# Rest-list pipeline moved one tile ahead: sort, choose, list, place and fill schedule across Vector, Scalar and Tensor engines, with a second start-up list bank

A Trainium2 kernel in raw Bass, reviewed for correctness before it was run.

## The reference

~~~python
import numpy as np
import jax
import jax.numpy as jnp
def _softmax(x, axis=-1):
    return jax.nn.softmax(x, axis=axis)
def _gelu(x):
    return jax.nn.gelu(x, approximate=True)
def _silu(x):
    return jax.nn.silu(x)
def _sigmoid(x):
    return jax.nn.sigmoid(x)
def _layernorm(x, axis=-1, eps=1e-05):
    m = jnp.mean(x, axis=axis, keepdims=True)
    v = jnp.var(x, axis=axis, keepdims=True)
    return (x - m) / jnp.sqrt(v + eps)
def _scatter_add(tgt, idx, src, axis=0):
    return tgt.at[idx].add(src)
def _segment_sum(src, seg, n):
    return jax.ops.segment_sum(src, seg, n)
kernel_name = 'mk_rec_standalone_d1_rec_r8_a6f00c'
def setup_inputs(seed: int=0):
    np.random.seed(seed)
    _w = jnp.asarray
    def _rec_inputs():
        import jax
        import jax.numpy as jnp
        _rk = jax.random.key(seed)
        r_sequence_ids = jax.random.randint(jax.random.fold_in(_rk, 1), (1024, 200), 35, 109962, jnp.int32)
        return r_sequence_ids
    r_sequence_ids = _rec_inputs()
    def _L0_rec_setup():
        import jax, jax.numpy as jnp
        import numpy as np
        N_ITEMS = 12500
        HIDDEN = 512
        BATCH = 64
        SEQ = 200
        key = jax.random.key(seed)
        k1, k2, k3 = jax.random.split(key, 3)
        sequence_ids = jax.random.randint(k1, (BATCH, SEQ), 0, 13750, dtype=jnp.int64 if jax.config.jax_enable_x64 else jnp.int32)
        emb_table = jax.random.normal(k2, (N_ITEMS, HIDDEN), dtype=jnp.float32) * 0.02
        proj_w = jax.random.normal(k3, (HIDDEN, N_ITEMS), dtype=jnp.float32) * 0.02
        proj_b = jnp.zeros((N_ITEMS,), dtype=jnp.float32)
        return {'sequence_ids': sequence_ids, 'emb_table': emb_table, 'proj_w': proj_w, 'proj_b': proj_b}
    _L0_rec_all = _L0_rec_setup()
    _L0_rec_in = {k: v for k, v in _L0_rec_all.items() if k in ('emb_table', 'proj_w', 'proj_b')}
    del _L0_rec_all
    return {'r_sequence_ids': r_sequence_ids, 'L0_rec_emb_table': _L0_rec_in['emb_table'], 'L0_rec_proj_w': _L0_rec_in['proj_w'], 'L0_rec_proj_b': _L0_rec_in['proj_b']}
def reference(r_sequence_ids, L0_rec_emb_table, L0_rec_proj_w, L0_rec_proj_b):
    import jax
    import jax.numpy as jnp
    def _L0_rec_ref(sequence_ids, emb_table, proj_w, proj_b):
        import jax, jax.numpy as jnp
        import numpy as np
        N_ITEMS = 12500
        HIDDEN = 512
        BATCH = 64
        SEQ = 200
        valid = sequence_ids < emb_table.shape[0]
        safe_ids = jnp.where(valid, sequence_ids, 0)
        seq_emb = emb_table[safe_ids]
        seq_emb = seq_emb * valid[..., None].astype(seq_emb.dtype)
        denom = jnp.maximum(valid.sum(axis=1, keepdims=True).astype(seq_emb.dtype), 1.0)
        user_repr = seq_emb.sum(axis=1) / denom
        logits = user_repr @ proj_w + proj_b
        return logits
    y = _L0_rec_ref(r_sequence_ids, L0_rec_emb_table, L0_rec_proj_w, L0_rec_proj_b)
    return y
_drawn_inputs = setup_inputs
def setup_inputs(seed=0):
    import zlib
    import numpy as np
    out = dict(_drawn_inputs(seed))
    spreads = {'L0_rec_proj_b': (0.0, 0.1)}
    factors = {'L0_rec_emb_table': 2.918, 'L0_rec_proj_w': 2.914}
    for name, (base, spread) in spreads.items():
        noise = np.random.default_rng([zlib.crc32(name.encode()), seed]).standard_normal(out[name].shape)
        drawn = base * np.exp(spread * noise) if base else spread * noise
        out[name] = jnp.asarray(drawn.astype(out[name].dtype))
    for name, factor in factors.items():
        out[name] = (out[name] * factor).astype(out[name].dtype)
    return out
~~~

## The kernel before

This version passed the check below.

~~~python
import concourse.bass as bass
from concourse import mybir
from contextlib import ExitStack
def mean_embedding_projection(nc, ids, table, proj, bias, out, FAST=26,
                              JOIN=(0, 10, 14, 17, 20, 22, 24, 26)):
    F32, F32R, BF16 = mybir.dt.float32, mybir.dt.float32r, mybir.dt.bfloat16
    I32, U32 = mybir.dt.int32, mybir.dt.uint32
    ALU, ACT, AX = mybir.AluOpType, mybir.ActivationFunctionType, mybir.AxisListType
    P = 128
    USERS, SEQ = ids.shape
    ITEMS, HID = table.shape
    TILES = USERS // P
    K = HID // P
    TOP = 8
    BW = 500
    NB = ITEMS // BW
    BACK = 1
    TURNS = TOP // BACK
    ROUNDS = 5
    SORTED = ROUNDS * TOP
    REST = SORTED - FAST
    REST_AT = 14
    LISTED = -(-FAST // TOP) * TOP
    RAW, SPLIT, BIAS, ROWS, PLACED, BANKS = 2, 5, 4, 12, 2, 6
    CH = 2
    ON_PE, DIAGS = ((0, FAST), (18, FAST), (24, FAST)), 4
    RAW_MORE, MORE_LOADS = 2, 16
    EARLY_TILES, EARLY_MORE = 5, 0
    PART_AT = (0, 32, 64)
    BIAS_ROWS = PART_AT[-1] + NB
    COLS = FAST * TILES
    GROUP, STAGE = 2, 6
    AGAIN = LISTED - FAST
    MORE = -(-(SEQ - FAST) // TOP)
    KEY_OPS = 4
    SORT_OPS = KEY_OPS + 2 * ROUNDS
    SORT_NEXT, SELECT_NEXT = (1, 5, 9, 13, 17), 19
    TURN_AHEAD, MEAN_AHEAD, REST_AHEAD, SUM_AHEAD = 1, 3, 3, 3
    RAW_AT, PARTS_AT = 2, 3
    VALUES, PLACE, TOTALS, BEFORE = P, P + REST, 2 * P, 2 * P + 2 * TILES
    assert NB * BW == ITEMS and FAST % CH == 0 and ROWS % CH == 0 and STAGE * GROUP * BW >= TILES * SEQ
    assert len(SORT_NEXT) == ROUNDS and PLACE < TOTALS
    assert NB <= PART_AT[1] and BIAS_ROWS <= P
    start = [max(0, q - (SPLIT - 1)) if t else 0 for t, q in enumerate(JOIN)]
    LOADS = start[-1] + NB
    steps = []
    for q in range(LOADS):
        for t in range(1, TILES):
            if JOIN[t] == q:
                steps += [(x, t, 1) for x in range(start[t], q)]
        here = [t for t in range(TILES) if JOIN[t] <= q < start[t] + NB]
        steps.append((q, here[0], len(here)))
    units = [(q, first + m) for q, first, n in steps for m in range(n)]
    UNITS = len(units)
    assert UNITS == TILES * NB
    first_unit = [min(r for r, (x, _) in enumerate(units) if x == q) for q in range(LOADS)]
    last_unit = [max(r for r, (x, _) in enumerate(units) if x == q) for q in range(LOADS)]
    joined = [min(r for r, (_, x) in enumerate(units) if x == t) for t in range(TILES)]
    stores, at = [], 0
    for q, first, n in steps:
        for m in range(0, n, GROUP):
            stores.append((at + m, q, first + m, min(GROUP, n - m)))
        at += n
    EARLY = joined[EARLY_TILES] + EARLY_MORE
    assert all(not r < EARLY < r + n for r, _, _, n in stores)
    late = sorted({q for q, _ in units[EARLY:]})
    late_first = [min(r for r, (x, _) in enumerate(units) if x == q and r >= EARLY) for q in late]
    late_last = [max(r for r, (x, _) in enumerate(units) if x == q) for q in late]
    pe_columns = [range(*ON_PE[t]) if t < len(ON_PE) else range(0) for t in range(TILES)]
    by_pe = [j in pe_columns[t] for t in range(TILES) for j in range(FAST)]
    nth = [sum(by_pe[x] == by_pe[c] for x in range(c)) for c in range(COLS)]
    dve_last = [max((c for c in range(FAST * t, FAST * (t + 1)) if not by_pe[c]), default=None) for t in range(TILES)]
    assert all(at % CH == 0 for pair in ON_PE for at in pair)
    def column_due(c):
        t, j = divmod(c, FAST)
        if by_pe[c]:
            return joined[t] - 2 - (FAST - 1 - j) // 3
        begin, end = joined[t - 1] - 2 if t > 1 else 0, joined[t] - SUM_AHEAD
        return begin + (end - begin) * j // (dve_last[t] - FAST * t)
    raw_slot = [q % (RAW + RAW_MORE) if q < MORE_LOADS else q % RAW for q in range(LOADS)]
    raw_turn = [sum(raw_slot[x] == raw_slot[q] for x in range(q + 1)) for q in range(LOADS)]
    raw_last = [max((x for x in range(q) if raw_slot[x] == raw_slot[q]), default=None) for q in range(LOADS)]
    assert MORE_LOADS < JOIN[TILES // 2]
    split_due = [None] * SPLIT + [min(last_unit[q - SPLIT] + 1, first_unit[q] - 1) for q in range(SPLIT, LOADS)]
    w_view = proj.rearrange("(k p) n -> p k n", p=P)
    out_view = out.rearrange("(m p) n -> p m n", p=P)
    ids_view = ids.rearrange("(m p) s -> p m s", p=P)
    bias_view = bias.rearrange("(b n) -> b n", n=BW)
    ctx = ExitStack()
    with ctx:
        def sb(name, shape, dt):
            return ctx.enter_context(nc.sbuf_tensor(name, shape, dt))
        def sem(name):
            return ctx.enter_context(nc.semaphore(name))
        ids_sb = sb("ids_sb", [P, TILES, SEQ], I32)
        shift = sb("shift", [P, SEQ], F32)
        key = sb("key", [P, SEQ], F32)
        top = sb("top", [P, TILES, SORTED], F32)
        index = sb("index", [P, TILES, SORTED], U32)
        count = sb("count", [P, TILES], F32)
        count1 = sb("count1", [P, TILES], F32)
        inv_count = sb("inv_count", [P, TILES], F32)
        limit = sb("limit", [P, MORE], I32)
        ones = sb("ones", [P, 1], F32)
        zero = sb("zero", [P, 1], F32)
        hit = sb("hit", [1, TILES, MORE], F32)
        rounds_f = sb("rounds_f", [1, 2 * TILES], F32)
        need = sb("need", [1, 2 * TILES], I32)
        many = sb("many", [P, 2 * TILES], BF16)
        fits = sb("fits", [P, TILES], F32)
        misses = sb("misses", [P, TILES], F32)
        rest = sb("rest", [P, TILES], BF16)
        before = sb("before", [P, TILES], F32)
        through = sb("through", [P, TILES], F32)
        ones_b = sb("ones_b", [P, P], BF16)
        earlier = sb("earlier", [P, P], BF16)
        slot_col = sb("slot_col", [P, 1], I32)
        slots = sb("slots", [P, P], F32)
        own_slot = sb("own_slot", [P, 1], F32)
        select = sb("select", [P, P], F32)
        mask = sb("mask", [P, TILES, FAST], F32)
        diag = sb("diag", [P, DIAGS, P], F32)
        pick = sb("pick", [BIAS_ROWS, NB], BF16)
        placed = sb("placed", [P, PLACED, P], F32)
        rank = sb("rank", [P, 1], F32)
        chosen = sb("chosen", [P, REST], F32)
        value = sb("value", [P, 1], F32)
        rest_index = sb("rest_index", [P, TILES], U32)
        rest_rows = sb("rest_rows", [P, HID], F32)
        rest_mean = sb("rest_mean", [P, HID], F32)
        rows = sb("rows", [P, ROWS, HID], F32)
        mean = sb("mean", [P, HID], F32)
        ident = sb("ident", [P, P], F32)
        with ExitStack() as over_means:
            raw_more = []
            for part in ("hi", "lo"):
                over_means.enter_context(nc.sbuf_tensor(f"before_raw_{part}", [P, TILES // 2, K * P], F32))
                raw_more.append(over_means.enter_context(nc.sbuf_tensor(f"raw_at_{part}", [P, K, BW], F32)))
                over_means.enter_context(nc.sbuf_tensor(f"behind_raw_{part}", [P, TILES // 2 * K * P - K * BW], F32))
        mean_hi = sb("mean_hi", [P, TILES, K * P], F32R)
        mean_lo = sb("mean_lo", [P, TILES, K * P], F32R)
        fb_key = sb("fb_key", [P, SEQ + AGAIN], F32)
        fb_top = sb("fb_top", [P, TOP], F32)
        fb_index = sb("fb_index", [P, TOP], U32)
        fb_rows = sb("fb_rows", [P, BACK, HID], F32)
        w_raw = sb("w_raw", [P, RAW, K, BW], F32)
        with ExitStack() as over_halves:
            last_halves = []
            for part in ("hi", "lo"):
                over_halves.enter_context(nc.sbuf_tensor(f"before_diags_{part}", [P, SPLIT - 1, K, BW], F32))
                last_halves.append(over_halves.enter_context(nc.sbuf_tensor(f"diags_at_{part}", [P, K * BW], F32)))
        w_hi = sb("w_hi", [P, SPLIT, K, BW], F32R)
        w_lo = sb("w_lo", [P, SPLIT, K, BW], F32R)
        bias_sb = sb("bias_sb", [P, BIAS, BW], F32)
        stage = sb("stage", [P, STAGE, GROUP, BW], F32)
        slot_row = diag[:, 0].bitcast(I32)
        first_diags = [half[:, P * i:P * (i + 1)] for half in last_halves for i in range(K * BW // P)]
        start_area = stage[:].rearrange("p g m n -> p (g m n)")
        valid = start_area[:, 0:TILES * SEQ].rearrange("p (t s) -> p t s", t=TILES)
        over = start_area[:, TILES * SEQ:TILES * (SEQ + MORE)].rearrange("p (t r) -> p t r", t=TILES)
        bias_raw = bias_sb[0:BIAS_ROWS, RAW_AT]
        bias_parts = bias_sb[0:BIAS_ROWS, PARTS_AT].bitcast(BF16)[:, 0:BW]
        acc = ctx.enter_context(nc.psum_tensor("acc", [P, BANKS, 512], F32))
        turned = ctx.enter_context(nc.psum_tensor("turned", [P, K * P], F32))
        sums = ctx.enter_context(nc.psum_tensor("sums", [P, HID], F32))
        overs = sums[0:1]
        first_list = acc[:, BANKS - 1]
        s_ids0 = sem("first_ids_loaded")
        s_ids = sem("ids_loaded")
        s_const = sem("constants_set")
        s_ident = sem("identity_built")
        s_sort = sem("sort_steps")
        s_index = sem("index_ready")
        s_totals = sem("totals_summed")
        s_before = sem("places_summed")
        s_select = sem("select_steps")
        s_listed = sem("rests_listed")
        s_placed = sem("places_ready")
        s_slot = sem("slot_steps")
        s_rest_index = sem("rest_index_ready")
        s_rest_zeroed = sem("rest_rows_zeroed")
        s_rest_rows = sem("rest_rows_gathered")
        s_rest = sem("rests_summed")
        s_rest_mean = sem("rest_means_ready")
        s_count = sem("count_steps")
        s_overs = sem("overs_summed")
        s_need = sem("needs_ready")
        s_zeroed = sem("rows_zeroed")
        s_rows = [sem(f"rows_gathered{i}") for i in range(ROWS)]
        s_added = sem("columns_added_by_tensor")
        s_summed = sem("columns_summed")
        s_cleared = sem("sums_cleared")
        s_mean = sem("means_ready")
        s_turned = sem("means_turned")
        s_mean_hi = sem("mean_hi_ready")
        s_mean_lo = sem("mean_lo_ready")
        s_fb = [sem(f"branch_steps{t}") for t in range(TILES)]
        s_fb_go = sem("branch_index_ready")
        s_fb_rows = sem("branch_rows_gathered")
        s_pool_passed = sem("pool_passed")
        s_dve_passed = sem("dve_passed")
        s_raw = [sem(f"w_loaded{i}") for i in range(RAW + RAW_MORE)]
        s_bias = [sem(f"bias_loaded{i}") for i in range(BIAS)]
        s_w_hi = sem("w_hi_ready")
        s_w_lo = sem("w_lo_ready")
        s_product = sem("products_done")
        s_moved_early = sem("banks_freed_early")
        s_moved = sem("banks_freed")
        s_masks = sem("masks_ready")
        s_diag = sem("diagonals_ready")
        s_bias_zero = sem("bias_rows_zeroed")
        s_bias_raw = sem("bias_rows_loaded")
        s_bias_hi = sem("bias_high_ready")
        s_bias_parts = sem("bias_split_steps")
        s_pick = sem("pick_steps")
        s_stored = [sem(f"stored{i}") for i in range(STAGE)]
        block = ctx.enter_context(nc.Block())
        def further(engine, t):
            return engine.value_load(need[0:1, t + TILES:t + TILES + 1], min_val=0, max_val=MORE)
        def further_before(engine, t):
            return engine.value_load(need[0:1, t:t + 1], min_val=0, max_val=MORE * TILES)
        def wait_moved(engine, n):
            if n <= EARLY:
                engine.wait_ge(s_moved_early, n)
            else:
                engine.wait_ge(s_moved, n - EARLY)
        def wait_used(engine, c):
            engine.wait_ge(s_added if by_pe[c] else s_summed, nth[c] + 1)
        def raw(q):
            return w_raw[:, raw_slot[q]] if raw_slot[q] < RAW else raw_more[raw_slot[q] - RAW][:]
        def diagonal_of(c):
            return first_diags[c] if c < FAST else diag[:, nth[c] % DIAGS]
        def list_of(t):
            return turned if t else first_list
        @block.sync
        def _(sp):
            def load_w(q):
                if raw_last[q] is not None:
                    sp.wait_ge(s_w_lo, raw_last[q] + 1)
                sp.dma_start(raw(q), w_view[:, :, bass.ts(q % NB, BW)]).then_inc(s_raw[raw_slot[q]], 16)
            def load_bias(i):
                if i == PARTS_AT:
                    sp.wait_ge(s_product, EARLY)
                elif i >= BIAS:
                    sp.wait_ge(s_moved, late_last[i - BIAS] + 1 - EARLY)
                sp.dma_start(bias_sb[:, i % BIAS], bias_view[late[i] % NB:late[i] % NB + 1].to_broadcast([P, BW])).then_inc(
                    s_bias[i % BIAS], 16)
            def store(g):
                r, q, first, n = stores[g]
                wait_moved(sp, r + n)
                sp.dma_start(out_view[:, first:first + n, bass.ts(q % NB, BW)],
                             stage[:, g % STAGE, 0:n]).then_inc(s_stored[g % STAGE], 16)
            sp.dma_start(ids_sb[:, 0], ids_view[:, 0]).then_inc(s_ids0, 16)
            sp.dma_start(ids_sb[:, 1:], ids_view[:, 1:]).then_inc(s_ids, 16)
            for q in range(RAW):
                load_w(q)
            sp.wait_ge(s_bias_zero, 1)
            for at in PART_AT:
                sp.dma_start(bias_raw[at:at + NB], bias_view).then_inc(s_bias_raw, 16)
            first_loads = [q for q in range(LOADS) if raw_last[q] is None or raw_last[q] < SPLIT]
            for q in first_loads[RAW:]:
                load_w(q)
            sp.wait_ge(s_bias_parts, 3)
            for r in range(UNITS):
                for g in range(len(stores)):
                    if stores[g][0] + stores[g][3] - 1 == r:
                        store(g)
                for q in range(len(first_loads), LOADS):
                    if split_due[raw_last[q]] == r:
                        load_w(q)
                for i in range(len(late)):
                    if r == (joined[EARLY_TILES - 1] if i < PARTS_AT else EARLY if i == PARTS_AT else late_last[i - BIAS]):
                        load_bias(i)
            for i in range(STAGE):
                sp.wait_ge(s_stored[i], 16 * len(range(i, len(stores), STAGE)))
        @block.gpsimd
        def _(pool):
            def alone():
                pool.sem_inc(s_pool_passed, 1)
            pool.memset(ident[:], 0.0).then_inc(s_ident, 1)
            pool.wait_ge(s_ident, 1)
            pool.affine_select(out=ident[:], in_=ident[:], compare_op=ALU.not_equal, fill=1.0, base=0,
                               pattern=[[-1, P]], channel_multiplier=1).then_inc(s_ident, 1)
            pool.iota(limit[:], pattern=[[TOP, MORE]], base=FAST, channel_multiplier=0).then_inc(s_ident, 1)
            pool.iota(slot_row, pattern=[[1, P]], base=0, channel_multiplier=0).then_inc(s_ident, 1)
            pool.iota(slot_col[:], pattern=[[1, 1]], base=0, channel_multiplier=1).then_inc(s_ident, 1)
            pool.memset(ones_b[:], 1.0).then_inc(s_ident, 1)
            pool.wait_ge(s_ident, 6)
            pool.affine_select(out=earlier[:], in_=ones_b[:], compare_op=ALU.is_ge, fill=0.0, base=-1,
                               pattern=[[1, P]], channel_multiplier=-1).then_inc(s_ident, 1)
            def gather(dst, column):
                return pool.indirect_dma_start(
                    out=dst, out_offset=None, in_=table,
                    in_offset=bass.IndirectOffsetOnAxis(ap=column, axis=0),
                    bounds_check=ITEMS - 1, oob_is_err=False)
            for t in range(TILES):
                for j in range(FAST):
                    c = FAST * t + j
                    if j == REST_AT:
                        pool.wait_ge(s_rest_index, t + 1)
                        if t:
                            pool.wait_ge(s_rest, t)
                        else:
                            pool.wait_ge(s_rest_zeroed, 1)
                        alone()
                        gather(rest_rows[:], rest_index[:, t:t + 1]).then_inc(s_rest_rows, 16)
                    if j % TOP == 0:
                        pool.wait_ge(s_index, ROUNDS * t + j // TOP + 1)
                    if c % CH == 0:
                        if c < ROWS:
                            pool.wait_ge(s_zeroed, c // CH + 1)
                        else:
                            wait_used(pool, c - ROWS + CH - 1)
                        alone()
                    elif j % TOP == 0:
                        alone()
                    gather(rows[:, c % ROWS], index[:, t, j:j + 1]).then_inc(s_rows[c % ROWS], 16)
                pool.wait_ge(s_need, 1)
                rounds = further(pool, t)
                with pool.If(rounds > 0):
                    rounds_before = further_before(pool, t)
                    with pool.Fori(0, rounds) as r:
                        for turn in range(TURNS):
                            pool.wait_ge(s_fb_go, TURNS * (rounds_before + r) + (turn + 1))
                            alone()
                            for c in range(BACK):
                                gather(fb_rows[:, c], fb_index[:, BACK * turn + c:BACK * turn + c + 1]).then_inc(
                                    s_fb_rows, 16)
        @block.scalar
        def _(act):
            def clear(g):
                nc.scalar.activation(rows[:, CH * g:CH * (g + 1)].rearrange("p c d -> p (c d)"),
                                     zero[:, 0:1].to_broadcast([P, CH * HID]), ACT.Copy).then_inc(s_zeroed, 1)
            def diagonal(c):
                if nth[c] >= len(pe_columns[0]) + DIAGS:
                    act.wait_ge(s_added, nth[c] - DIAGS + 1)
                t, j = divmod(c, FAST)
                nc.scalar.activation(diagonal_of(c), ident[:], ACT.Copy, scale=mask[:, t, j:j + 1]).then_inc(s_diag, 1)
            def move_out(r):
                g = max(x for x in range(len(stores)) if stores[x][0] <= r)
                if r == stores[g][0] and g >= STAGE:
                    act.wait_ge(s_stored[g % STAGE], 16 * (g // STAGE))
                act.wait_ge(s_product, r + 1)
                nc.scalar.activation(stage[:, g % STAGE, r - stores[g][0]], acc[:, r % BANKS, 0:BW],
                                     ACT.Copy).then_inc(s_moved_early, 1)
            def w_high(q):
                if q >= SPLIT:
                    act.wait_ge(s_product, last_unit[q - SPLIT] + 1)
                if q == SPLIT - 1:
                    act.wait_ge(s_added, len(pe_columns[0]))
                act.wait_ge(s_raw[raw_slot[q]], 16 * raw_turn[q])
                nc.scalar.activation(w_hi[:, q % SPLIT], raw(q), ACT.Copy).then_inc(s_w_hi, 1)
            def mean_high(t):
                act.wait_ge(s_turned, t + 1)
                if t == TILES // 2:
                    act.wait_ge(s_w_lo, MORE_LOADS)
                nc.scalar.activation(mean_hi[:, t], turned[:], ACT.Copy).then_inc(s_mean_hi, 1)
            def place(t):
                act.wait_ge(s_rest_index, t + 1)
                nc.scalar.activation(placed[:, t % PLACED], list_of(t)[:, 0:P], ACT.Copy).then_inc(s_placed, 1)
            def rest_share(t):
                if t < len(ON_PE):
                    act.wait_ge(s_added, sum(len(x) for x in pe_columns[0:t + 1]))
                act.wait_ge(s_rest, t + 1)
                nc.scalar.activation(rest_mean[:], turned[:], ACT.Copy,
                                     scale=inv_count[:, t:t + 1]).then_inc(s_rest_mean, 1)
            act.wait_ge(s_const, 1)
            for g in range(ROWS // CH):
                clear(g)
            nc.scalar.activation(rest_rows[:], zero[:, 0:1].to_broadcast([P, HID]), ACT.Copy).then_inc(s_rest_zeroed, 1)
            w_high(0)
            act.wait_ge(s_masks, 2)
            for c in pe_columns[0][0:8]:
                diagonal(c)
            act.wait_ge(s_bias_raw, 16 * len(PART_AT))
            nc.scalar.activation(bias_parts, bias_raw, ACT.Copy).then_inc(s_bias_hi, 1)
            for c in pe_columns[0][8:]:
                diagonal(c)
            place(0)
            w_high(1)
            w_high(2)
            w_high(3)
            rest_share(0)
            mean_high(0)
            w_high(4)
            for r in range(UNITS):
                if r in joined[:-1]:
                    place(joined.index(r) + 1)
                if r + TURN_AHEAD in joined[1:]:
                    mean_high(joined.index(r + TURN_AHEAD))
                for t in range(1, TILES):
                    if r + (2 if t < len(ON_PE) else REST_AHEAD) == joined[t]:
                        rest_share(t)
                for c in range(FAST, COLS):
                    if by_pe[c] and column_due(c) == r + 1:
                        diagonal(c)
                for q in range(SPLIT, LOADS):
                    if split_due[q] == r:
                        w_high(q)
                if r < EARLY:
                    move_out(r)
        @block.vector
        def _(dve):
            def alone():
                dve.sem_inc(s_dve_passed, 1)
            def keys(dst, t, step, at):
                dve.tensor_scalar(shift[:], ids_sb[:, t], 0.0, float(ITEMS), ALU.is_lt, ALU.mult).then_inc(step, 1)
                dve.wait_ge(step, at + 1)
                dve.tensor_tensor(dst, shift[:], ids_sb[:, t], ALU.add).then_inc(step, 1)
                dve.wait_ge(step, at + 2)
                dve.tensor_scalar(dst, dst, 0.0, -1.0, ALU.max, ALU.mult).then_inc(step, 1)
                dve.wait_ge(step, at + 3)
                dve.tensor_scalar(dst, dst, float(ITEMS), 0.0, ALU.add, ALU.max).then_inc(step, 1)
                dve.wait_ge(step, at + 4)
            def sort(t, r):
                at = SORT_OPS * t
                if r == 0:
                    keys(key[:], t, s_sort, at)
                eight = top[:, t, TOP * r:TOP * (r + 1)]
                dve.max(eight, key[:]).then_inc(s_sort, 1)
                dve.wait_ge(s_sort, at + KEY_OPS + 2 * r + 1)
                dve.tensor_scalar(index[:, t, TOP * r:TOP * (r + 1)], eight, -1.0, float(ITEMS),
                                  ALU.mult, ALU.add).then_inc(s_index, 1)
                dve.match_replace(key[:], eight, key[:], -1.0).then_inc(s_sort, 1)
                dve.wait_ge(s_sort, at + KEY_OPS + 2 * r + 2)
            def add_further(t):
                rounds = further(dve, t)
                with dve.If(rounds > 0):
                    rounds_before = further_before(dve, t)
                    keys(fb_key[:, 0:SEQ], t, s_fb[t], 0)
                    at = KEY_OPS
                    for r in range(LISTED // TOP):
                        dve.max(fb_top[:], fb_key[:, 0:SEQ]).then_inc(s_fb[t], 1)
                        dve.wait_ge(s_fb[t], at + 2 * r + 1)
                        dve.match_replace(fb_key[:, 0:SEQ], fb_top[:], fb_key[:, 0:SEQ], -1.0).then_inc(s_fb[t], 1)
                        dve.wait_ge(s_fb[t], at + 2 * r + 2)
                    at += 2 * (LISTED // TOP) + 1
                    dve.tensor_copy(fb_key[:, SEQ:], fb_top[:, TOP - AGAIN:]).then_inc(s_fb[t], 1)
                    dve.wait_ge(s_fb[t], at)
                    per_round = TOP + 2
                    with dve.Fori(0, rounds) as r:
                        step = per_round * r + at
                        dve.max(fb_top[:], fb_key[:]).then_inc(s_fb[t], 1)
                        dve.wait_ge(s_fb[t], step + 1)
                        alone()
                        dve.match_replace(fb_key[:], fb_top[:], fb_key[:], -1.0).then_inc(s_fb[t], 1)
                        dve.tensor_scalar(fb_index[:], fb_top[:], -1.0, float(ITEMS), ALU.mult, ALU.add)
                        for turn in range(TURNS):
                            dve.memset(fb_rows[:], 0.0).then_inc(s_fb_go, 1)
                            done = TURNS * (rounds_before + r) + (turn + 1)
                            dve.wait_ge(s_fb_rows, 16 * BACK * done)
                            for c in range(BACK):
                                dve.tensor_tensor(sums[:], sums[:], fb_rows[:, c], ALU.add).then_inc(s_fb[t], 1)
                                dve.wait_ge(s_fb[t], step + (2 + BACK * turn + c + 1))
                            alone()
            def add_column(c):
                t, j = divmod(c, FAST)
                dve.wait_ge(s_rows[c % ROWS], 16 * (c // ROWS + 1))
                if j == 0:
                    dve.wait_ge(s_mean, t)
                    dve.tensor_scalar(sums[:], rows[:, c % ROWS], mask[:, t, j:j + 1], None, ALU.mult).then_inc(s_summed, 1)
                else:
                    dve.wait_ge(s_summed, nth[c])
                    dve.scalar_tensor_tensor(sums[:], rows[:, c % ROWS], mask[:, t, j:j + 1], sums[:], ALU.mult,
                                             ALU.add).then_inc(s_summed, 1)
            def choose(t):
                if t:
                    dve.wait_ge(s_listed, t)
                dve.tensor_scalar(select[:], slots[:], through[:, t:t + 1], None, ALU.is_lt).then_inc(s_select, 1)
                dve.wait_ge(s_select, 2 * t + 1)
                dve.scalar_tensor_tensor(select[:], slots[:], before[:, t:t + 1], select[:], ALU.is_ge,
                                         ALU.mult).then_inc(s_select, 1)
            def fill_slots(t):
                dve.wait_ge(s_listed, t + 1)
                dve.tensor_scalar(rank[:], list_of(t)[:, PLACE:PLACE + 1], -1.0, own_slot[:], ALU.mult, ALU.add).then_inc(s_slot, 1)
                dve.wait_ge(s_slot, 3 * t + 1)
                dve.scalar_tensor_tensor(chosen[:], slots[:, 0:REST], rank[:], list_of(t)[:, VALUES:VALUES + REST],
                                         ALU.is_equal, ALU.mult).then_inc(s_slot, 1)
                dve.wait_ge(s_slot, 3 * t + 2)
                dve.tensor_reduce(value[:], chosen[:], AX.X, ALU.add).then_inc(s_slot, 1)
                dve.wait_ge(s_slot, 3 * t + 3)
                dve.tensor_scalar(rest_index[:, t:t + 1], value[:], -1.0, float(ITEMS),
                                  ALU.mult, ALU.add).then_inc(s_rest_index, 1)
            def sum_further(t):
                if t:
                    dve.wait_ge(s_summed, nth[dve_last[t]] + 1)
                else:
                    dve.memset(sums[:], 0.0).then_inc(s_cleared, 1)
                    dve.wait_ge(s_cleared, 1)
                add_further(t)
            def mean_of(t):
                if t:
                    dve.wait_ge(s_turned, t)
                dve.wait_ge(s_rest_mean, t + 1)
                dve.scalar_tensor_tensor(mean[:], sums[:], inv_count[:, t:t + 1], rest_mean[:], ALU.mult,
                                         ALU.add).then_inc(s_mean, 1)
            def mean_low(t):
                dve.wait_ge(s_mean_hi, t + 1)
                dve.tensor_tensor(mean_lo[:, t], turned[:], mean_hi[:, t].bitcast(F32), ALU.subtract).then_inc(
                    s_mean_lo, 1)
            def w_low(q):
                dve.wait_ge(s_w_hi, q + 1)
                half = K // 2
                dve.tensor_tensor(w_lo[:, q % SPLIT, 0:half], raw(q)[:, 0:half],
                                  w_hi[:, q % SPLIT, 0:half].bitcast(F32), ALU.subtract)
                dve.tensor_tensor(w_lo[:, q % SPLIT, half:], raw(q)[:, half:],
                                  w_hi[:, q % SPLIT, half:].bitcast(F32), ALU.subtract).then_inc(s_w_lo, 1)
            def move_out(r):
                q, _ = units[r]
                g = max(x for x in range(len(stores)) if stores[x][0] <= r)
                i = late.index(q)
                if r == late_first[i]:
                    dve.wait_ge(s_bias[i % BIAS], 16 * (i // BIAS + 1))
                if r == stores[g][0] and g >= STAGE:
                    dve.wait_ge(s_stored[g % STAGE], 16 * (g // STAGE))
                dve.wait_ge(s_product, r + 1)
                dve.tensor_tensor(stage[:, g % STAGE, r - stores[g][0]], acc[:, r % BANKS, 0:BW],
                                  bias_sb[:, i % BIAS], ALU.add).then_inc(s_moved, 1)
            dve.memset(zero[:], 0.0).then_inc(s_const, 1)
            dve.memset(ones[:], 1.0).then_inc(s_const, 1)
            dve.memset(bias_raw, 0.0).then_inc(s_bias_zero, 1)
            dve.wait_ge(s_ids0, 16)
            for r in range(ROUNDS):
                sort(0, r)
            dve.wait_ge(s_ids, 16)
            dve.tensor_scalar(valid, ids_sb[:], float(ITEMS), None, ALU.is_lt).then_inc(s_count, 1)
            dve.wait_ge(s_count, 1)
            dve.tensor_reduce(count[:], valid, AX.X, ALU.add).then_inc(s_count, 1)
            dve.wait_ge(s_count, 2)
            dve.tensor_scalar(many[:, 0:TILES], count[:], -float(FAST), 0.0, ALU.add, ALU.max).then_inc(s_count, 1)
            dve.tensor_scalar(many[:, TILES:], count[:], float(SORTED), None, ALU.is_gt).then_inc(s_count, 1)
            dve.tensor_scalar(count1[:], count[:], 1.0, None, ALU.max).then_inc(s_count, 1)
            dve.wait_ge(s_ident, 7)
            dve.tensor_tensor(over, count[:].rearrange("p (t o) -> p t o", o=1).to_broadcast([P, TILES, MORE]),
                              limit[:].rearrange("p (o r) -> p o r", o=1).to_broadcast([P, TILES, MORE]),
                              ALU.is_gt).then_inc(s_count, 1)
            dve.tensor_copy(slots[:], slot_row).then_inc(s_masks, 1)
            dve.wait_ge(s_masks, 1)
            dve.tensor_tensor(mask[:], count[:].rearrange("p (t o) -> p t o", o=1).to_broadcast([P, TILES, FAST]),
                              slots[:, 0:FAST].rearrange("p (o j) -> p o j", o=1).to_broadcast([P, TILES, FAST]),
                              ALU.is_gt).then_inc(s_masks, 1)
            dve.tensor_copy(own_slot[:], slot_col[:])
            dve.wait_ge(s_count, 5)
            dve.reciprocal(inv_count[:], count1[:]).then_inc(s_count, 1)
            dve.wait_ge(s_totals, 1)
            dve.tensor_scalar(misses[:], first_list[:, TOTALS + TILES:TOTALS + 2 * TILES], 0.5, None, ALU.is_lt).then_inc(s_count, 1)
            dve.wait_ge(s_count, 8)
            dve.scalar_tensor_tensor(fits[:], first_list[:, TOTALS:TOTALS + TILES], P + 0.5, misses[:], ALU.is_lt,
                                     ALU.mult).then_inc(s_count, 1)
            dve.wait_ge(s_count, 9)
            dve.tensor_tensor(rest[:], many[:, 0:TILES], fits[:], ALU.mult).then_inc(s_count, 1)
            dve.tensor_scalar(misses[:], fits[:], -1.0, 1.0, ALU.mult, ALU.add).then_inc(s_count, 1)
            dve.wait_ge(s_overs, 1)
            dve.tensor_scalar(hit[:].rearrange("o t r -> o (t r)"), overs[0:1, 0:TILES * MORE], 1.0, None,
                              ALU.min).then_inc(s_count, 1)
            dve.wait_ge(s_before, 1)
            dve.tensor_copy(before[:], first_list[:, BEFORE:BEFORE + TILES]).then_inc(s_count, 1)
            dve.wait_ge(s_count, 13)
            dve.tensor_tensor(through[:], before[:], rest[:], ALU.add).then_inc(s_count, 1)
            dve.wait_ge(s_count, 14)
            choose(0)
            dve.tensor_tensor(hit[:], hit[:], misses[0:1].rearrange("o (t r) -> o t r", r=1).to_broadcast([1, TILES, MORE]),
                              ALU.mult).then_inc(s_count, 1)
            fill_slots(0)
            low, lowest = (slice(at, at + NB) for at in PART_AT[1:])
            dve.tensor_tensor(pick[:], ident[0:BIAS_ROWS, 0:NB], ident[0:BIAS_ROWS, low], ALU.add).then_inc(s_pick, 1)
            dve.wait_ge(s_pick, 1)
            dve.tensor_tensor(pick[:], pick[:], ident[0:BIAS_ROWS, lowest], ALU.add).then_inc(s_pick, 1)
            dve.wait_ge(s_count, 15)
            dve.memset(rounds_f[:, 0:1], 0.0)
            for t in range(1, TILES):
                dve.tensor_reduce(rounds_f[:, t:t + 1], hit[:, 0:t].rearrange("o t r -> o (t r)"), AX.X, ALU.add)
            dve.tensor_reduce(rounds_f[:, TILES:], hit[:], AX.X, ALU.add).then_inc(s_count, 1)
            dve.wait_ge(s_count, 16)
            dve.tensor_copy(need[:], rounds_f[:]).then_inc(s_need, 1)
            dve.wait_ge(s_need, 1)
            for r in range(ROUNDS):
                sort(1, r)
            dve.wait_ge(s_bias_hi, 1)
            dve.tensor_tensor(bias_parts[low], bias_raw[low], bias_parts[low], ALU.subtract)
            dve.tensor_tensor(bias_raw[lowest], bias_raw[lowest], bias_parts[lowest], ALU.subtract).then_inc(s_bias_parts, 1)
            dve.wait_ge(s_bias_parts, 1)
            dve.tensor_copy(bias_parts[lowest], bias_raw[lowest]).then_inc(s_bias_parts, 1)
            dve.wait_ge(s_bias_parts, 2)
            dve.tensor_tensor(bias_parts[lowest], bias_raw[lowest], bias_parts[lowest], ALU.subtract).then_inc(
                s_bias_parts, 1)
            w_low(0)
            choose(1)
            w_low(1)
            sum_further(0)
            w_low(2)
            for r in range(ROUNDS):
                sort(2, r)
            mean_of(0)
            w_low(3)
            mean_low(0)
            for c in range(FAST, FAST + 4):
                add_column(c)
            fill_slots(1)
            w_low(4)
            for r in range(UNITS):
                if r >= EARLY:
                    move_out(r)
                if r and r in joined[:-1]:
                    fill_slots(joined.index(r) + 1)
                for q in range(SPLIT, LOADS):
                    if split_due[q] == r:
                        w_low(q)
                for t in range(1, len(ON_PE)):
                    if r + 2 == joined[t]:
                        mean_of(t)
                for c in range(FAST, COLS):
                    if not by_pe[c] and column_due(c) == r and c >= FAST + 4:
                        add_column(c)
                        t, j = divmod(c, FAST)
                        if 1 < t and t + 1 < TILES and j in SORT_NEXT:
                            sort(t + 1, SORT_NEXT.index(j))
                        if t + 1 < TILES and j == (SELECT_NEXT if t > 1 else 15):
                            choose(t + 1)
                for t in range(1, TILES):
                    if r + MEAN_AHEAD == joined[t]:
                        sum_further(t)
                        if t >= len(ON_PE):
                            mean_of(t)
                if r + TURN_AHEAD + 1 in joined[1:]:
                    mean_low(joined.index(r + TURN_AHEAD + 1))
        @block.tensor
        def _(pe):
            def turn(t):
                pe.wait_ge(s_mean, t + 1)
                if t:
                    pe.wait_ge(s_mean_lo, t)
                for k in range(K):
                    last = nc.tensor.transpose(turned[:, k * P:(k + 1) * P], mean[:, k * P:(k + 1) * P], ident[:])
                last.then_inc(s_turned, 1)
            def list_rest(t):
                pe.wait_ge(s_select, 2 * t + 2)
                if t:
                    pe.wait_ge(s_mean_lo, t)
                place_in = list_of(t)
                nc.tensor.transpose(place_in[:, 0:P], select[:], ident[:])
                nc.tensor.matmul(place_in[:, VALUES:VALUES + REST], select[:], top[:, t, FAST:SORTED], start=True, stop=True)
                nc.tensor.matmul(place_in[:, PLACE:PLACE + 1], select[:], before[:, t:t + 1],
                                 start=True, stop=True).then_inc(s_listed, 1)
            def sum_rest(t):
                pe.wait_ge(s_placed, t + 1)
                pe.wait_ge(s_rest_rows, 16 * (t + 1))
                nc.tensor.matmul(turned[:], placed[:, t % PLACED], rest_rows[:], start=t > 0,
                                 stop=t >= len(ON_PE)).then_inc(s_rest, 1)
            def sum_column(c):
                t, j = divmod(c, FAST)
                pe.wait_ge(s_rows[c % ROWS], 16 * (c // ROWS + 1))
                pe.wait_ge(s_diag, nth[c] + 1)
                nc.tensor.matmul(turned[:], diagonal_of(c), rows[:, c % ROWS], start=j == 0,
                                 stop=j == FAST - 1).then_inc(s_added, 1)
            pe.wait_ge(s_count, 6)
            pe.wait_ge(s_const, 2)
            pe.wait_ge(s_ident, 7)
            nc.tensor.matmul(first_list[:, TOTALS:TOTALS + 2 * TILES], ones_b[:], many[:], start=True, stop=True).then_inc(s_totals, 1)
            nc.tensor.matmul(overs[0:1, 0:TILES * MORE], ones[:], start_area[:, TILES * SEQ:TILES * (SEQ + MORE)],
                             start=True, stop=True).then_inc(s_overs, 1)
            pe.wait_ge(s_count, 10)
            nc.tensor.matmul(first_list[:, BEFORE:BEFORE + TILES], earlier[:], rest[:], start=True, stop=True).then_inc(s_before, 1)
            pe.wait_ge(s_count, 14)
            list_rest(0)
            for c in pe_columns[0]:
                if c == FAST - CH:
                    sum_rest(0)
                sum_column(c)
            turn(0)
            pe.wait_ge(s_bias_parts, 3)
            pe.wait_ge(s_pick, 2)
            for r in range(UNITS):
                for t in range(1, TILES):
                    if r == (column_due(FAST * t + ON_PE[t][0]) if t < len(ON_PE) else joined[t] - REST_AHEAD):
                        sum_rest(t)
                for c in range(FAST, COLS):
                    if by_pe[c] and column_due(c) == r:
                        sum_column(c)
                if r + TURN_AHEAD in joined[1:]:
                    turn(joined.index(r + TURN_AHEAD))
                q, t = units[r]
                if r == first_unit[q]:
                    pe.wait_ge(s_w_lo, q + 1)
                if r >= BANKS:
                    wait_moved(pe, r - BANKS + 1)
                bank = acc[:, r % BANKS, 0:BW]
                if r == joined[t]:
                    pe.wait_ge(s_mean_hi, t + 1)
                for part in range(3):
                    if r == joined[t] and part == 2:
                        pe.wait_ge(s_mean_lo, t + 1)
                    for k in range(K):
                        hi, lo = (x[:, t, k * P:(k + 1) * P] for x in (mean_hi, mean_lo))
                        high, low = (x[:, q % SPLIT, k] for x in (w_hi, w_lo))
                        first, second = ((hi, high), (hi, low), (lo, high))[part]
                        last = nc.tensor.matmul(bank, first, second, start=part + k == 0,
                                                stop=part == 2 and k == K - 1 and r >= EARLY)
                if r in joined[:-1]:
                    list_rest(t + 1)
                if r < EARLY:
                    last = nc.tensor.matmul(bank, pick[:, q % NB:q % NB + 1].to_broadcast([BIAS_ROWS, P]), bias_parts,
                                            start=False, stop=True)
                last.then_inc(s_product, 1)
_INS = ["r_sequence_ids", "L0_rec_emb_table", "L0_rec_proj_w", "L0_rec_proj_b"]
def kernel(**inputs):
    import numpy as _np
    import concourse.bacc as _bacc
    from concourse import mybir as _mybir
    from concourse.bass_utils import run_bass_kernel_spmd as _run
    nc = _bacc.Bacc("TRN2", target_bir_lowering=False, num_devices=1)
    arrays, args = {}, []
    for name in _INS:
        a = _np.ascontiguousarray(inputs[name])
        arrays[f"in_{name}_dram"] = a
        args.append(nc.dram_tensor(f"in_{name}_dram", a.shape, _mybir.dt.from_np(a.dtype), kind="ExternalInput").ap())
    shape = (arrays["in_r_sequence_ids_dram"].shape[0], arrays["in_L0_rec_proj_w_dram"].shape[1])
    args.append(nc.dram_tensor("out_0_dram", shape, _mybir.dt.float32, kind="ExternalOutput").ap())
    mean_embedding_projection(nc, *args)
    r = _run(nc, [arrays], core_ids=[0])
    return r.results[0]["out_0_dram"]
~~~

## The change

The change prepares each tile's list of leftover rows one tile earlier, so that its gather no longer sits close to the tile's join. Tile 1's list gets its own PSUM bank, `second_list`, and is built while the Tensor engine still sums tile 0's columns. Later lists are built in `turned` two units after the join of the tile two before (`LIST_AFTER`). The Vector engine now sorts and chooses for tile `t + 2` between the column additions of tile `t`, and the start-up weight splits move earlier to release loads sooner.

~~~diff
--- before.py
+++ after.py
@@ -33,9 +33,9 @@
     AGAIN = LISTED - FAST
     MORE = -(-(SEQ - FAST) // TOP)
     KEY_OPS = 4
     SORT_OPS = KEY_OPS + 2 * ROUNDS
-    SORT_NEXT, SELECT_NEXT = (1, 5, 9, 13, 17), 19
+    SORT_NEXT, SELECT_NEXT, LIST_AFTER = (0, 3, 6, 9, 12), 15, 2
     TURN_AHEAD, MEAN_AHEAD, REST_AHEAD, SUM_AHEAD = 1, 3, 3, 3
     RAW_AT, PARTS_AT = 2, 3
     VALUES, PLACE, TOTALS, BEFORE = P, P + REST, 2 * P, 2 * P + 2 * TILES
     assert NB * BW == ITEMS and FAST % CH == 0 and ROWS % CH == 0 and STAGE * GROUP * BW >= TILES * SEQ
@@ -65,8 +65,9 @@
     assert all(not r < EARLY < r + n for r, _, _, n in stores)
     late = sorted({q for q, _ in units[EARLY:]})
     late_first = [min(r for r, (x, _) in enumerate(units) if x == q and r >= EARLY) for q in late]
     late_last = [max(r for r, (x, _) in enumerate(units) if x == q) for q in late]
+    listed = [None, None] + [joined[t - 2] + LIST_AFTER for t in range(2, TILES)]
     pe_columns = [range(*ON_PE[t]) if t < len(ON_PE) else range(0) for t in range(TILES)]
     by_pe = [j in pe_columns[t] for t in range(TILES) for j in range(FAST)]
     nth = [sum(by_pe[x] == by_pe[c] for x in range(c)) for c in range(COLS)]
     dve_last = [max((c for c in range(FAST * t, FAST * (t + 1)) if not by_pe[c]), default=None) for t in range(TILES)]
@@ -163,9 +164,9 @@
         acc = ctx.enter_context(nc.psum_tensor("acc", [P, BANKS, 512], F32))
         turned = ctx.enter_context(nc.psum_tensor("turned", [P, K * P], F32))
         sums = ctx.enter_context(nc.psum_tensor("sums", [P, HID], F32))
         overs = sums[0:1]
-        first_list = acc[:, BANKS - 1]
+        first_list, second_list = acc[:, BANKS - 1], acc[:, BANKS - 2]
         s_ids0 = sem("first_ids_loaded")
         s_ids = sem("ids_loaded")
         s_const = sem("constants_set")
         s_ident = sem("identity_built")
@@ -230,9 +231,9 @@
             return w_raw[:, raw_slot[q]] if raw_slot[q] < RAW else raw_more[raw_slot[q] - RAW][:]
         def diagonal_of(c):
             return first_diags[c] if c < FAST else diag[:, nth[c] % DIAGS]
         def list_of(t):
-            return turned if t else first_list
+            return (first_list, second_list)[t] if t < 2 else turned
         @block.sync
         def _(sp):
             def load_w(q):
                 if raw_last[q] is not None:
@@ -371,22 +372,23 @@
             w_high(0)
             act.wait_ge(s_masks, 2)
             for c in pe_columns[0][0:8]:
                 diagonal(c)
+            w_high(1)
             act.wait_ge(s_bias_raw, 16 * len(PART_AT))
             nc.scalar.activation(bias_parts, bias_raw, ACT.Copy).then_inc(s_bias_hi, 1)
             for c in pe_columns[0][8:]:
                 diagonal(c)
             place(0)
-            w_high(1)
             w_high(2)
             w_high(3)
+            place(1)
             rest_share(0)
             mean_high(0)
             w_high(4)
             for r in range(UNITS):
-                if r in joined[:-1]:
-                    place(joined.index(r) + 1)
+                if r - 1 in listed:
+                    place(listed.index(r - 1))
                 if r + TURN_AHEAD in joined[1:]:
                     mean_high(joined.index(r + TURN_AHEAD))
                 for t in range(1, TILES):
                     if r + (2 if t < len(ON_PE) else REST_AHEAD) == joined[t]:
@@ -573,37 +575,38 @@
             dve.tensor_reduce(rounds_f[:, TILES:], hit[:], AX.X, ALU.add).then_inc(s_count, 1)
             dve.wait_ge(s_count, 16)
             dve.tensor_copy(need[:], rounds_f[:]).then_inc(s_need, 1)
             dve.wait_ge(s_need, 1)
+            w_low(0)
+            w_low(1)
             for r in range(ROUNDS):
                 sort(1, r)
+            choose(1)
+            w_low(2)
+            w_low(3)
             dve.wait_ge(s_bias_hi, 1)
             dve.tensor_tensor(bias_parts[low], bias_raw[low], bias_parts[low], ALU.subtract)
             dve.tensor_tensor(bias_raw[lowest], bias_raw[lowest], bias_parts[lowest], ALU.subtract).then_inc(s_bias_parts, 1)
             dve.wait_ge(s_bias_parts, 1)
             dve.tensor_copy(bias_parts[lowest], bias_raw[lowest]).then_inc(s_bias_parts, 1)
             dve.wait_ge(s_bias_parts, 2)
             dve.tensor_tensor(bias_parts[lowest], bias_raw[lowest], bias_parts[lowest], ALU.subtract).then_inc(
                 s_bias_parts, 1)
-            w_low(0)
-            choose(1)
-            w_low(1)
-            sum_further(0)
-            w_low(2)
             for r in range(ROUNDS):
                 sort(2, r)
+            sum_further(0)
+            fill_slots(1)
+            choose(2)
             mean_of(0)
-            w_low(3)
             mean_low(0)
+            w_low(4)
             for c in range(FAST, FAST + 4):
                 add_column(c)
-            fill_slots(1)
-            w_low(4)
             for r in range(UNITS):
                 if r >= EARLY:
                     move_out(r)
-                if r and r in joined[:-1]:
-                    fill_slots(joined.index(r) + 1)
+                if r - 1 in listed:
+                    fill_slots(listed.index(r - 1))
                 for q in range(SPLIT, LOADS):
                     if split_due[q] == r:
                         w_low(q)
                 for t in range(1, len(ON_PE)):
@@ -612,12 +615,12 @@
                 for c in range(FAST, COLS):
                     if not by_pe[c] and column_due(c) == r and c >= FAST + 4:
                         add_column(c)
                         t, j = divmod(c, FAST)
-                        if 1 < t and t + 1 < TILES and j in SORT_NEXT:
-                            sort(t + 1, SORT_NEXT.index(j))
-                        if t + 1 < TILES and j == (SELECT_NEXT if t > 1 else 15):
-                            choose(t + 1)
+                        if t + 2 < TILES and j in SORT_NEXT:
+                            sort(t + 2, SORT_NEXT.index(j))
+                        if t + 2 < TILES and j == SELECT_NEXT:
+                            choose(t + 2)
                 for t in range(1, TILES):
                     if r + MEAN_AHEAD == joined[t]:
                         sum_further(t)
                         if t >= len(ON_PE):
@@ -634,17 +637,17 @@
                     last = nc.tensor.transpose(turned[:, k * P:(k + 1) * P], mean[:, k * P:(k + 1) * P], ident[:])
                 last.then_inc(s_turned, 1)
             def list_rest(t):
                 pe.wait_ge(s_select, 2 * t + 2)
-                if t:
-                    pe.wait_ge(s_mean_lo, t)
+                if t > 1:
+                    pe.wait_ge(s_mean_lo, t - 1)
                 place_in = list_of(t)
                 nc.tensor.transpose(place_in[:, 0:P], select[:], ident[:])
                 nc.tensor.matmul(place_in[:, VALUES:VALUES + REST], select[:], top[:, t, FAST:SORTED], start=True, stop=True)
                 nc.tensor.matmul(place_in[:, PLACE:PLACE + 1], select[:], before[:, t:t + 1],
                                  start=True, stop=True).then_inc(s_listed, 1)
             def sum_rest(t):
-                pe.wait_ge(s_placed, t + 1)
+                pe.wait_ge(s_placed, min(t + 2, TILES) if t else 1)
                 pe.wait_ge(s_rest_rows, 16 * (t + 1))
                 nc.tensor.matmul(turned[:], placed[:, t % PLACED], rest_rows[:], start=t > 0,
                                  stop=t >= len(ON_PE)).then_inc(s_rest, 1)
             def sum_column(c):
@@ -663,8 +666,10 @@
             nc.tensor.matmul(first_list[:, BEFORE:BEFORE + TILES], earlier[:], rest[:], start=True, stop=True).then_inc(s_before, 1)
             pe.wait_ge(s_count, 14)
             list_rest(0)
             for c in pe_columns[0]:
+                if c == FAST - 3 * CH:
+                    list_rest(1)
                 if c == FAST - CH:
                     sum_rest(0)
                 sum_column(c)
             turn(0)
@@ -683,8 +688,10 @@
                 if r == first_unit[q]:
                     pe.wait_ge(s_w_lo, q + 1)
                 if r >= BANKS:
                     wait_moved(pe, r - BANKS + 1)
+                if r == BANKS - 2:
+                    pe.wait_ge(s_placed, 2)
                 bank = acc[:, r % BANKS, 0:BW]
                 if r == joined[t]:
                     pe.wait_ge(s_mean_hi, t + 1)
                 for part in range(3):
@@ -695,10 +702,10 @@
                         high, low = (x[:, q % SPLIT, k] for x in (w_hi, w_lo))
                         first, second = ((hi, high), (hi, low), (lo, high))[part]
                         last = nc.tensor.matmul(bank, first, second, start=part + k == 0,
                                                 stop=part == 2 and k == K - 1 and r >= EARLY)
-                if r in joined[:-1]:
-                    list_rest(t + 1)
+                if r in listed:
+                    list_rest(listed.index(r))
                 if r < EARLY:
                     last = nc.tensor.matmul(bank, pick[:, q % NB:q % NB + 1].to_broadcast([BIAS_ROWS, P]), bias_parts,
                                             start=False, stop=True)
                 last.then_inc(s_product, 1)
~~~

## The check

The check is the build for the chip, then a run in the instruction-level simulator with its race detector on. The run must end, and the outputs must be finite and agree with the reference within bounds. The ways it can end:

A. it passes
B. a data race: two accesses to the same memory (SBUF, PSUM or DRAM) that nothing orders, a PSUM bank conflict among them
C. a semaphore race: a wait that different increments can meet, or an increment or clear that is not ordered with a wait and can change what the wait sees
D. deadlock or hang: instructions wait on each other for ever, whether the build finds the cycle, the simulator stops, or the run times out
E. NaN or inf turns up in an output or on the way
F. wrong values: finite, but they differ from the reference by more than the check allows
G. a read of memory that was never written or still holds another tile's data, or an access out of bounds
H. the build refuses the kernel: no space, an operand or instruction that the hardware rules do not allow, or a check of the builder such as low-precision accumulation
I. the chip stops the program with an error

## The review, before the run

**Schedule numbers.** `joined` is [0, 10, 22, 35, 51, 65, 81, 98], `EARLY` is 65, and `listed` is [None, None, 2, 12, 24, 37, 53, 67].

**Sort coverage, the place of least trust.** Every tile needs all five `sort(t, r)` calls, and `sort(t, 0)` also runs `keys`.
- Tiles 0, 1 and 2 are sorted before the unit loop.
- Tile 3 must now come from tile 1's columns, through `sort(t + 2, SORT_NEXT.index(j))` with `SORT_NEXT` = (0, 3, 6, 9, 12).
- That call sits under `column_due(c) == r and c >= FAST + 4`.
- Tile 1's columns j = 0..3 (c = 26..29) are added earlier by `for c in range(FAST, FAST + 4): add_column(c)`, which makes no sort call.
- So j = 0 and j = 3 never reach the condition, and `sort(3, 0)` and `sort(3, 1)` are never emitted.
- The old code excluded tile 1 here with `1 < t`, so its guard did no harm.

**Semaphore count.** `SORT_OPS` is 4 + 2·5 = 14.
- After tiles 0 to 2, `s_sort` stands at 42.
- The first tile-3 sort is `sort(3, 2)` at j = 6, due at 7·6//17 = unit 2.
- With r = 2 it skips `keys`, issues `dve.max` (`s_sort` becomes 43), then waits for `at + KEY_OPS + 2 * r + 1` = 42 + 4 + 4 + 1 = 51.
- Only this Vector stream increments `s_sort`, and all its later increments lie behind the wait. It can never be met.
- The rest follows. Scalar stops at `place(2)` in unit 3, because `fill_slots(2)` is never reached and `s_rest_index` stays at 2. Tensor then lacks `w_lo` and freed banks, and Sync never sees its stores.

**Could something fail earlier?**
- Bank 4 (`second_list`): Tensor writes it in `list_rest(1)`. Vector reads it in `fill_slots(1)` after `s_listed` 2, and Scalar in `place(1)` after `s_rest_index` 2. The product of unit 4 waits `s_placed` 2. Safe.
- Bank 5: its readers finish before `s_placed` 1, which `sum_rest(0)` awaits. Safe.
- `select`: `choose(1)` waits `s_listed` 1 and `choose(2)` waits 2, while Tensor waits `2 * t + 2`. Safe.
- `turned`: `list_rest(1)` falls inside tile 0's accumulation but writes another bank. `list_rest(2)` at unit 2 waits `s_mean_lo` 1; `s_mean_hi` 1 was awaited at unit 0. Safe.
- `placed`: two slots. For every tile after tile 0, `sum_rest(t)` waits `min(t + 2, TILES)`, so the next list has left `turned` before the accumulation starts there. Safe in design.
- Start-up order: Vector's `w_low(1)` needs `w_high(1)`, which now follows the first eight diagonals and needs only its load and `s_masks`. Vector's `w_low(3)` needs `w_high(3)`, behind `place(0)`, whose `s_rest_index` 1 is already posted. `place(1)` needs `fill_slots(1)`, which needs `list_rest(1)` after column 19, whose gathers and diagonals do not depend on it. No cycle.
- `w_low(5)` at unit 1 and `w_low(6)` at unit 2 follow `w_high`, which waits for the product that last used the slot. Raw slots wait on `s_w_lo`. Safe.
- `rest_rows`: tile 1's gather waits `s_rest` 1. Safe.
- `sums`: the memset and branch come before `mean_of(0)`, and `add_column(26)` waits `s_mean` 1. Safe.
- Build: no new tensor or semaphore, `len(SORT_NEXT) == ROUNDS` holds, and slices and dtypes are unchanged.

**Values.** Without `keys` for tile 3, `key` would still hold tile 2's leftovers and `top[:, 3, 0:16]` would stay unwritten. The wait stops the program before either can matter.

Chances: A 2%, B 2%, C 1%, D 92%, E 0.5%, F 1%, G 1%, H 0.3%, I 0.2%.

Forecast: D.

## The result

The version deadlocked.

~~~text
DeadlockException: Deadlock detected!
simulate(): machine quiescent with 8 timeline(s) still parked — deadlock:
  core 0 I-2182: parked on SemWait { wait: SyncWait { sync_type: semaphore, id: 112, ant_name: Some("rest_index_ready"), wait_mode: sem_ge_imm, wait_value: Some(3), wait_reg: None }, receive_overhead_ns: 8 }
  core 0 I-2184: parked on DeviceAcquire { device: Engine { engine: Activation, component: WAIT_STAGE }, role: OTHER, parts: DeviceParts { mask: 65535, mode: 0 } }
  core 0 I-2918: parked on SemWait { wait: SyncWait { sync_type: semaphore, id: 104, ant_name: Some("sort_steps"), wait_mode: sem_ge_imm, wait_value: Some(51), wait_reg: None }, receive_overhead_ns: 7 }
  core 0 I-2919: parked on DeviceAcquire { device: Engine { engine: DVE, component: WAIT_STAGE }, role: OTHER, parts: DeviceParts { mask: 65535, mode: 0 } }
  core 0 I-2922: parked on DeviceAcquire { device: Engine { engine: DVE, component: WAIT_STAGE }, role: OTHER, parts: DeviceParts { mask: 65535, mode: 0 } }
  core 0 I-5458: parked on SemWait { wait: SyncWait { sync_type: semaphore, id: 110, ant_name: Some("places_ready"), wait_mode: sem_ge_imm, wait_value: Some(3), wait_reg: None }, receive_overhead_ns: 12 }
  core 0 I-765: parked on SemWait { wait: SyncWait { sync_type: semaphore, id: 134, ant_name: Some("columns_summed"), wait_mode: sem_ge_imm, wait_value: Some(8), wait_reg: None }, receive_overhead_ns: 8 }
  core 0 I-84: parked on SemWait { wait: SyncWait { sync_type: semaphore, id: 163, ant_name: Some("banks_freed_early"), wait_mode: sem_ge_imm, wait_value: Some(4), wait_reg: None }, receive_overhead_ns: 0 }
  Core 0: DVE waits for an instruction of its own.
  The program has branches, so an instruction said to be still to come may never run.
  Core 0: DVE is stuck at I-2918 (TensorScalarPtr, kernel.py:424): sort_steps (Sem104) is 43 and must be >= 51. DVE I-2919 (MatchReplace, kernel.py:426) would add 1, but comes 1 instruction after this wait, on the same engine; 60 more instructions would add to it.
  Core 0: PL is stuck at I-765 (EventSemaphore, just before kernel.py:293): columns_summed (Sem134) is 7 and must be >= 8. DVE I-2923 (TensorScalarPtr, kernel.py:466) would add 1, but comes 3 instructions after I-2918, where DVE is stuck; 164 more instructions would add to it.
  Core 0: SP is stuck at I-84 (DMACopy, kernel.py:252): banks_freed_early (Sem163) is 3 and must be >= 4. ACT I-2187 (Activation, kernel.py:345) would add 1, but comes 3 instructions after I-2182, where ACT is stuck; 61 more instructions would add to it.
[cut]
~~~

## The repair

A later version passed the same check. Against the failing version:

~~~diff
--- before.py
+++ after.py
@@ -472,6 +472,12 @@
                 dve.wait_ge(s_select, 2 * t + 1)
                 dve.scalar_tensor_tensor(select[:], slots[:], before[:, t:t + 1], select[:], ALU.is_ge,
                                          ALU.mult).then_inc(s_select, 1)
+            def sort_ahead(c):
+                t, j = divmod(c, FAST)
+                if t + 2 < TILES and j in SORT_NEXT:
+                    sort(t + 2, SORT_NEXT.index(j))
+                if t + 2 < TILES and j == SELECT_NEXT:
+                    choose(t + 2)
             def fill_slots(t):
                 dve.wait_ge(s_listed, t + 1)
                 dve.tensor_scalar(rank[:], list_of(t)[:, PLACE:PLACE + 1], -1.0, own_slot[:], ALU.mult, ALU.add).then_inc(s_slot, 1)
@@ -601,6 +607,7 @@
             w_low(4)
             for c in range(FAST, FAST + 4):
                 add_column(c)
+                sort_ahead(c)
             for r in range(UNITS):
                 if r >= EARLY:
                     move_out(r)
@@ -615,11 +622,7 @@
                 for c in range(FAST, COLS):
                     if not by_pe[c] and column_due(c) == r and c >= FAST + 4:
                         add_column(c)
-                        t, j = divmod(c, FAST)
-                        if t + 2 < TILES and j in SORT_NEXT:
-                            sort(t + 2, SORT_NEXT.index(j))
-                        if t + 2 < TILES and j == SELECT_NEXT:
-                            choose(t + 2)
+                        sort_ahead(c)
                 for t in range(1, TILES):
                     if r + MEAN_AHEAD == joined[t]:
                         sum_further(t)
~~~

## Which parts matter

Each of these was run through the same check:

- only the part of the repair at lines 475 to 475 (from `def fill_slots(t):`) of the failing version: deadlocked, as before
- the repair without its part at lines 604 to 604 (from `for r in range(UNITS):`) of the failing version: deadlocked, as before
- the repair without its part at lines 618 to 622 (from `t, j = divmod(c, FAST)`) of the failing version: passed the check

## Why

**The fault.** The change takes tile 3's sort out of tile 2's columns and puts it into tile 1's, through `if t + 2 < TILES and j in SORT_NEXT:` with `SORT_NEXT` = (0, 3, 6, 9, 12). This hook runs only under `if not by_pe[c] and column_due(c) == r and c >= FAST + 4:`. Tile 1's first four columns, j = 0 to 3, are issued before the unit loop by `for c in range(FAST, FAST + 4):`, whose body is only `add_column(c)`. So `sort(3, 0)` and `sort(3, 1)` are never emitted.

The old code guarded its hook with `1 < t`. Its sort calls began with tile 2, all of whose columns go through the unit loop.

**The arithmetic.** A tile's sort adds `SORT_OPS` = 4 + 2·5 = 14 to `s_sort`, so tiles 0 to 2 leave it at 42. Tile 1's Vector columns are due at 7·j//17, so j = 6 falls in unit 2, and there the first tile-3 call is `sort(3, 2)`. With r = 2 it skips `keys`. Its `dve.max` raises the semaphore to 43, and the next wait asks for 42 + 4 + 4 + 1 = 51. The tool prints the same pair: "sort_steps (Sem104) is 43 and must be >= 51".

The tool also counts what is left: one `MatchReplace` and 60 more, 61 in all. That is 5 from the rest of tile 3 and 56 from tiles 4 to 7. Then 43 + 61 = 104, against 8 · 14 = 112 intended. The missing 8 are the 6 of `sort(3, 0)` and the 2 of `sort(3, 1)`.

**Who waits for whom.** In Vector's stream the wait comes first, and every later increment of `s_sort` comes after it on the same engine. Vector therefore waits for itself.

- Scalar, at unit 3, reaches `place(2)` and waits for `rest_index_ready` 3. The increment is in `fill_slots(2)`, in Vector's unit 3, behind the stuck unit 2.
- Tensor waits for `places_ready` 3 in `sum_rest(1)`, at unit 6. Scalar's `place(2)` would give it.
- Sync waits for `banks_freed_early` 4. Scalar's `move_out(3)` would give it, but it follows `place(2)`.
- Pool waits for `columns_summed` 8. It stands at 7, for j = 0 to 6, and the eighth is the next column on Vector.

**The repair.** The curing line is `sort_ahead(c)` in the four-column loop. It emits `sort(3, 0)` at j = 0 and `sort(3, 1)` at j = 3. After them `s_sort` is 50, and the `dve.max` of `sort(3, 2)` makes it 51. This is a cure and not a silencing. The calls also run `keys` for tile 3 and write `top[:, 3, 0:16]` and its indices, which nothing else wrote.

The runs of parts agree:

- The helper's definition alone deadlocked as before.
- The repair without the call in the four-column loop deadlocked as before, so this repair needs that call.
- The repair without the rewrite inside the unit loop passed, so that rewrite only removes duplicated code.

The definition is needed because the new call names it. Writing the hook inline in the four-column loop should do the same; not run.

**Not settled.** No run shows what the outputs would be if the waits had been lowered to fit the missing steps. Reading the code, `key` would still hold tile 2's leftovers; not run. The old `SORT_NEXT` of (1, 5, 9, 13, 17) with the new hook would also lose its first entry, since 1 lies among the four early columns; not run.

## On a chip

It would hang on a chip too: the wait for 51 stands in Vector's own stream ahead of every increment that could meet it, so the other engines stop behind it. This rests on the code and on the Trainium skill's "Debugging Trainium Hangs", which names unsatisfiable semaphore waits as a cause of hangs and says that such an execute ends in a timeout or status 1204.

## The review in hindsight

The review was right, down to the values 43 and 51. The deciding step was to ask, for every tile, which code emits each of its five sorts. It then compared `SORT_NEXT` with the columns that really reach the hook: "Tile 1's columns j = 0..3" are issued by the four-column loop, "which makes no sort call". Adding up `SORT_OPS` turned the omission into a wait that could not be met.

One detail of the aftermath is wrong: "Tensor then lacks `w_lo` and freed banks". The tool shows a wait parked on `places_ready` 3, and in the code it is Tensor that waits on that semaphore. The code shows why. At unit 6, `sum_rest(1)` comes before the waits on `s_w_lo` and on freed banks. Neither of those would have blocked that unit: `w_low(6)` is due at unit 2, ahead of that unit's columns, and one freed bank was wanted when three were free. The forecast did not depend on this.

## What to carry to other kernels

When work is hung on the iterations of a loop, list every place that issues those iterations, peeled or hoisted ones included, and check that each trigger index reaches the hook. When such work moves to an earlier tile, see whether an old guard such as `1 < t` kept it away from a peeled prefix. For waits on absolute counts, add up the increments the program really emits before the first wait that changed.
